# A change to a kernel

A Trainium2 kernel in raw Bass. Each change is traced through the code before it is run; then its result is given, and at the end why.

## The inputs

From the reference program:

~~~python
kernel_name = 'mk_seq_postln_d1_jaxref_r4_d1c03f'
~~~

The reference program's inputs, by name, type and shape:

~~~text
L0_attn_hidden_state: float32 [2, 1024, 512]
L0_attn_Wq: float32 [512, 512]
L0_attn_bq: float32 [512]
L0_attn_Wk: float32 [512, 128]
L0_attn_bk: float32 [128]
L0_attn_Wv: float32 [512, 128]
L0_attn_bv: float32 [128]
L0_attn_Wo: float32 [512, 512]
L0_attn_bo: float32 [512]
L0_ffn_gate_w: float32 [32, 512]
L0_ffn_w_gate_up: float32 [32, 512, 704]
L0_ffn_w_down: float32 [32, 352, 512]
L0_ffn_ws_gate_up: float32 [512, 1408]
L0_ffn_ws_down: float32 [704, 512]
~~~

## The kernel

This version passes the check below. Parts that the changes do not touch are left out, as marked.

~~~python
from contextlib import ExitStack
import concourse.bass as bass
from concourse import mybir
F32 = mybir.dt.float32
BF16 = mybir.dt.bfloat16
I32 = mybir.dt.int32
U32 = mybir.dt.uint32
ALU = mybir.AluOpType
ACT = mybir.ActivationFunctionType
AX = mybir.AxisListType
P = 128
NB, SEQ, H = 2, 1024, 512
T = NB * SEQ
HC = H // P
NH, NG, HD = 32, 8, 16
REP = NH // NG
KV = NG * HD
UNITS = NB * NG
QT = SEQ // P
BLK = 512
NBLK = T // BLK
BT = BLK // P
# ... lines 23 to 30 left out
E, K, G, TG = 32, 6, 8, 3
C = 96
SCALE = 16.0
I = 352
FT = [(0, 128), (128, 128), (256, 96)]
SI = 704
SFT = [(n * P, min(P, SI - n * P)) for n in range((SI + P - 1) // P)]
# ... lines 38 to 43 stand in the diff
def build(nc, x, Wq, bq, Wk, bk, Wv, bv, Wo, bo, gate_w, w_gate_up, w_down, ws_gate_up, ws_down, out):
    xf = x.rearrange("b s h -> (b s) h")
    of = out.rearrange("b s h -> (b s) h")
    q_parts = nc.dram_tensor("q_parts", (3, H, T), BF16).ap()
    k_parts = nc.dram_tensor("k_parts", (3, KV, T), BF16).ap()
    o_raw = nc.dram_tensor("o_raw", (UNITS, P, SEQ), F32).ap()
    inv_den = nc.dram_tensor("inv_den", (NB * NH, SEQ), F32).ap()
    x1_rows = nc.dram_tensor("x1_rows", (T, H), F32).ap()
    x1T_blocks = nc.dram_tensor("x1T_blocks", (NBLK, P, HC * BLK), F32).ap()
    total = nc.dram_tensor("total", (T + C, H), F32).ap()
    with ExitStack() as ctx:
        def sb(name, shape, dt, where=ctx):
            return where.enter_context(nc.sbuf_tensor(name, shape, dt))
        def sem(name):
            return ctx.enter_context(nc.semaphore(name))
        pair = [ctx.enter_context(nc.psum_tensor(f"pair{n}", [P, 1024], F32)) for n in range(4)]
        def bank(n):
            return pair[n // 2][:, (n % 2) * 512:(n % 2) * 512 + 512]
        ident = sb("ident", [P, P], F32)
        Wo_sb = sb("Wo_sb", [P, HC, H], F32)
        bo_bc = sb("bo_bc", [P, H], F32)
        gw_rows = sb("gw_rows", [E, H], F32)
        gwT = sb("gwT", [P, HC, E], F32)
        wsgu = sb("wsgu", [P, HC, 2 * SI], F32)
        wsd = sb("wsd", [P, NSF, H], F32)
        eps_col = sb("eps_col", [P, 1], F32)
# ... lines 70 to 114 left out
        before = sb("before", [P, P], BF16, st2)
# ... lines 116 to 130 left out
        pre1 = [sb(f"pre1_{k}", [P, H], F32, st3) for k in range(2)]
# ... lines 132 to 134 left out
        x1_out = [sb(f"x1_out{k}", [P, BT, H], F32, st3) for k in range(2)]
        x1T = [sb(f"x1T{k}", [P, HC, BLK], F32, st3) for k in range(2)]
        sb("room3", [P, ROOM3], F32, st3)
        num = [sb(f"num{k}", [P, HC, BLK], F32, st3) for k in range(2)]
        inv = [sb(f"inv{k}", [P, HC, BLK], F32, st3) for k in range(2)]
        x_res = [sb(f"x_res{k}", [P, BT, H], F32, st3) for k in range(2)]
# ... lines 141 to 143 left out
        wd = [sb(f"wd{k}", [P, len(FT), H], F32, st6) for k in range(2)]
        xg = [sb(f"xg{k}", [C, H], F32, st6) for k in range(GR)]
# ... lines 146 to 148 left out
        e_out = [sb(f"e_out{k}", [C, H], F32, st6) for k in range(2)]
        st4 = ExitStack()
        sx = [sb(f"sx{k}", [P, HC, BLK], F32, st4) for k in range(2)]
        sx_rows = sb("sx_rows", [P, BT, H], F32, st4)
        s_sig = [sb(f"s_sig{k}", [P, BLK], F32, st4) for k in range(2)]
        s_hid = sb("s_hid", [P, NSF, BLK], F32, st4)
        s_sum = [sb(f"s_sum{k}", [P, BT, H], F32, st4) for k in range(2)]
        st4.close()
        st7 = ExitStack()
        wgu += [sb(f"wgu{k}", [P, HC, 2 * I], F32, st7) for k in range(2, GR)]
# ... lines 159 to 169 stand in the diff
        w_loaded = sem("w_loaded")
        w2_loaded = sem("w2_loaded")
        consts_made = sem("consts_made")
        ones_made = sem("ones_made")
        pool_step = sem("pool_step")
        bias_ready = sem("bias_ready")
        x_loaded = [sem(f"x_loaded{k}") for k in range(2)]
        x_turned = sem("x_turned")
        xT_act = sem("xT_act")
        xT_dve = sem("xT_dve")
# ... lines 180 to 182 left out
        v_kept = sem("v_kept")
        part1 = sem("part1")
        full_ready = sem("full_ready")
# ... lines 186 to 189 left out
        gw_loaded = sem("gw_loaded")
        gw_turned = sem("gw_turned")
# ... lines 192 to 195 left out
        s_reduced = sem("s_reduced")
# ... lines 197 to 239 left out
        sx_loaded = [sem(f"sx_loaded{k}") for k in range(2)]
        sx1_loaded = sem("sx1_loaded")
        s_gate = sem("s_gate")
        s_up = sem("s_up")
        s_silu = sem("s_silu")
        s_hidden = sem("s_hidden")
# ... lines 246 to 254 left out
        gathered = [sem(f"gathered{k}") for k in range(GR)]
        xg_turned = sem("xg_turned")
        xgT_ready = sem("xgT_ready")
        e_up = sem("e_up")
        e_silu = sem("e_silu")
        e_hidden = sem("e_hidden")
# ... lines 261 to 273 stand in the diff
        JOBS = HC + 1
        def project_sync(sp):
            sp.dma_start(x_in[0][:], xf[0:BLK, :].rearrange("(t p) h -> p t h", p=P)).then_inc(x_loaded[0], 16)
            for dst, src in ((Wq_sb, Wq), (Wk_sb, Wk), (Wv_sb, Wv)):
                sp.dma_start(dst[:], src.rearrange("(c p) n -> p c n", p=P)).then_inc(w_loaded, 16)
            with nc.allow_non_contiguous_dma(reason="biases as columns"):
# ... lines 280 to 282 left out
            sp.dma_start(x_in[1][:], xf[BLK:2 * BLK, :].rearrange("(t p) h -> p t h", p=P)).then_inc(x_loaded[1], 16)
            sp.dma_start(gw_rows[:], gate_w).then_inc(gw_loaded, 16)
            sp.dma_start(Wo_sb[:], Wo.rearrange("(c p) n -> p c n", p=P)).then_inc(w2_loaded, 16)
            sp.dma_start(bo_bc[:], bo.rearrange("(a n) -> a n", a=1).broadcast_to([P, H])).then_inc(w2_loaded, 16)
            sp.dma_start(wsgu[:], ws_gate_up.rearrange("(c p) n -> p c n", p=P)).then_inc(w2_loaded, 16)
            full = SI // P
            sp.dma_start(wsd[:, 0:full, :],
                         ws_down[0:full * P, :].rearrange("(c p) n -> p c n", p=P)).then_inc(w2_loaded, 16)
            sp.dma_start(wsd[0:SI - full * P, full, :], ws_down[full * P:SI, :]).then_inc(w2_loaded, 16)
            for blk in range(NBLK):
                for j in range(JOBS):
                    m = JOBS * blk + j
                    sp.wait_ge(part3, m + 1)
                    tok = slice(blk * BLK, (blk + 1) * BLK)
                    dst = q_parts[:, j * P:(j + 1) * P, tok] if j < HC else k_parts[:, :, tok]
                    sp.dma_start(dst.rearrange("s p n -> p s n"), qk_split[m % 2][:]).then_inc(parts_stored[m % 2], 16)
                if blk == 2:
                    for k in range(2):
                        sp.wait_ge(parts_stored[k], 16 * (JOBS + 1))
                    load_unit(sp, 0, 0)
                    load_unit(sp, 1, 1)
                if blk + 2 < NBLK:
                    sp.wait_ge(x_turned, HC * (blk + 1))
                    rows = xf[(blk + 2) * BLK:(blk + 3) * BLK, :]
                    sp.dma_start(x_in[blk % 2][:], rows.rearrange("(t p) h -> p t h", p=P)).then_inc(x_loaded[blk % 2], 16)
        def project_pool(pool):
            nc.gpsimd.memset(ident[:], 0.0).then_inc(pool_step, 1)
# ... lines 310 to 313 left out
            nc.gpsimd.memset(eps_col[:], EPS).then_inc(consts_made, 1)
# ... lines 315 to 318 left out
            with pool.Fori(0, NB) as i:
                for m in range(2 * JOBS):
                    pool.wait_ge(rest_ready, 2 * JOBS * i + m + 3)
                    settle(pool)
                    nc.gpsimd.tensor_copy(qk_split[m % 2][:, 1, :], qk_rest[m % 2][:]).then_inc(part2, 1)
        def project_tensor(pe):
            pe.wait_ge(consts_made, 5)
            with pe.Fori(0, NB) as i:
                for k in range(2):
                    blk = 2 * i + k
                    pe.wait_ge(x_loaded[k], 16 * i + 16)
                    for c in range(HC):
                        pe.wait_ge(xT_act if c % 2 == 0 else xT_dve, 2 * blk + c // 2 + 1)
                        for t in range(BT):
                            last = nc.tensor.transpose(bank(c % 2)[:, t * P:(t + 1) * P],
                                                       x_in[k][:, t, c * P:(c + 1) * P], ident[:])
                        last.then_inc(x_turned, 1)
                    pe.wait_ge(w_loaded, 96)
                    pe.wait_ge(xT_act, 2 * blk + 3)
                    pe.wait_ge(xT_dve, 2 * blk + 3)
                    for j in range(JOBS):
                        pe.wait_ge(full_ready, JOBS * blk + j + 1)
                        w = Wq_sb[:, :, j * P:(j + 1) * P] if j < HC else Wk_sb[:]
                        for c in range(HC):
                            last = nc.tensor.matmul(bank(2 + j), w[:, c, :], xT[k][:, c, :], start=(c == 0), stop=(c == HC - 1))
                        last.then_inc(job_done, 1)
                    pe.wait_ge(v_kept, blk + 1)
                    for t in range(BT):
                        for c in range(HC):
                            last = nc.tensor.matmul(bank(7)[:, t * P:(t + 1) * P], xT[k][:, c, t * P:(t + 1) * P],
                                                    Wv_sb[:, c, :], start=(c == 0), stop=(c == HC - 1))
                    last.then_inc(v_done, 1)
        def project_scalar(act):
            act.sem_inc(xT_act, 1)
            act.sem_inc(full_ready, JOBS)
            act.wait_ge(bias_ready, 2)
            with act.Fori(0, NB) as i:
                for k in range(2):
                    blk = 2 * i + k
                    for c in (0, 2):
                        act.wait_ge(x_turned, HC * blk + c + 1)
                        act.wait_ge(v_done, blk + 1)
                        nc.scalar.activation(xT[k][:, c, :], bank(0), ACT.Copy).then_inc(xT_act, 1)
                    for j in range(JOBS):
                        m = JOBS * k + j
                        act.wait_ge(job_done, JOBS * blk + j + 1)
                        act.wait_ge(rest_ready, JOBS * blk + j + 1)
                        nc.scalar.activation(qk_full[m % 2][:], bank(2 + j), ACT.Identity, bias=bias_qk[:, j:j + 1],
                                             scale=HD ** -0.5 if j < HC else 1.0).then_inc(full_ready, 1)
                        act.wait_ge(full_ready, JOBS * blk + j + JOBS + 1)
                        act.wait_ge(parts_stored[m % 2], 16 * JOBS * i + 16 * (m // 2) + 16)
                        nc.scalar.activation(qk_split[m % 2][:, 0, :], qk_full[m % 2][:], ACT.Copy).then_inc(part1, 1)
        def project_vector(dve):
            dve.sem_inc(xT_dve, 1)
            dve.sem_inc(rest_ready, 2)
            nc.vector.memset(V_all[:], 1.0).then_inc(ones_made, 1)
            dve.wait_ge(w_loaded, 96)
            nc.vector.tensor_scalar(bias_qk[:, 0:HC], bias_in[:, 0:HC], HD ** -0.5, None, ALU.mult).then_inc(bias_ready, 1)
            nc.vector.tensor_copy(bias_qk[:, HC:HC + 1], bias_in[:, HC:HC + 1]).then_inc(bias_ready, 1)
            dve.sem_inc(v_kept, 1)
            dve.wait_ge(ones_made, 1)
            with dve.Fori(0, NB) as i:
                for k in range(2):
                    blk = 2 * i + k
                    for c in (1, 3):
                        dve.wait_ge(x_turned, HC * blk + c + 1)
                        dve.wait_ge(v_done, blk + 1)
                        nc.vector.tensor_copy(xT[k][:, c, :], bank(1)).then_inc(xT_dve, 1)
                    for j in range(JOBS):
                        m = JOBS * k + j
                        n = JOBS * blk + j
                        dve.wait_ge(part1, n + 1)
                        dve.wait_ge(full_ready, n + JOBS + 1)
                        nc.vector.tensor_tensor(qk_rest[m % 2][:], qk_full[m % 2][:], qk_split[m % 2][:, 0, :],
                                                ALU.subtract).then_inc(rest_ready, 1)
                        dve.wait_ge(rest_ready, n + 3)
                        dve.wait_ge(part2, n + 1)
                        nc.vector.tensor_tensor(qk_split[m % 2][:, 2, :], qk_rest[m % 2][:], qk_split[m % 2][:, 1, :],
                                                ALU.subtract).then_inc(part3, 1)
                    dve.wait_ge(v_done, blk + 3)
                    dst = V_all[:, bass.ds(i * NG, NG), k * BT:(k + 1) * BT, 0:HD].rearrange("p g t d -> p t g d")
                    nc.vector.tensor_tensor(dst, bank(7).rearrange("p (t g d) -> p t g d", t=BT, g=NG),
                                            bv_bc[:].rearrange("p (a g d) -> p a g d", a=1, g=NG).broadcast_to([P, BT, NG, HD]),
                                            ALU.add).then_inc(v_kept, 1)
            dve.wait_ge(gw_turned, 1)
            nc.vector.tensor_copy(gwT[:], bank(7)[:, 0:HC * E].rearrange("p (c e) -> p c e", c=HC)).then_inc(gw_ready, 1)
        def known(e, *which):
            return isinstance(e, int) and e in which
        def load_unit(sp, u, buf):
            b, g = u // NG, u % NG
            for s, (kp, qp) in enumerate(TERMS):
                rows = slice(s * HD, (s + 1) * HD)
                for qb in range(2):
                    sp.dma_start(Qa[buf][rows, qb, :, :],
                                 q_parts[qp, bass.ds(g * REP * HD, REP * HD), bass.ds(b * SEQ + qb * BLK, BLK)]
                                 .rearrange("(h d) n -> d h n", h=REP)).then_inc(qk_loaded[buf], 16)
                sp.dma_start(Ka[buf][rows, :], k_parts[kp, bass.ds(g * HD, HD), bass.ds(b * SEQ, SEQ)])\
                  .then_inc(qk_loaded[buf], 16)
        LOADS = 48 * len(TERMS)
        def by_units(eng, emit):
# ... lines 419 to 422 left out
            for u in range(13, UNITS):
                emit(u, u % 3, u // 3)
        def attend_sync(sp):
            for k in range(2):
                sp.wait_ge(parts_stored[k], 16 * (JOBS * NB + 1))
# ... lines 428 to 458 left out
        def attend_pool(pool):
            pool.sem_inc(max_ready, 2)
            pool.wait_ge(v_kept, NBLK + 1)
            def split_max(u, qb):
# ... lines 463 to 465 left out
                step = 3 * (2 * u + qb)
                nc.gpsimd.tensor_copy(max_split[qb][:, 0, :], max_full[qb][:]).then_inc(max_step, 1)
                pool.wait_ge(max_step, step + 1)
                settle(pool)
                nc.gpsimd.tensor_tensor(max_rest[:], max_full[qb][:], max_split[qb][:, 0, :], ALU.subtract).then_inc(max_step, 1)
                pool.wait_ge(max_step, step + 2)
                settle(pool)
                nc.gpsimd.tensor_copy(max_split[qb][:, 1, :], max_rest[:]).then_inc(max_step, 1)
                pool.wait_ge(max_step, step + 3)
                settle(pool)
                nc.gpsimd.tensor_tensor(max_split[qb][:, 2, :], max_rest[:], max_split[qb][:, 1, :],
                                        ALU.subtract).then_inc(max_ready, 1)
            def copy_V(u, k):
                nc.gpsimd.tensor_copy(V_unit[k][:].rearrange("p t d -> p (t d)"),
                                      V_all[:, bass.ds(u, 1), :, :].rearrange("p a t d -> p (a t d)")).then_inc(v_unit_ready, 1)
            for k in range(2):
                pool.sem_inc(max_rows[k], 48)
# ... lines 483 to 503 left out
        def score_half(pe, g, buf, n, half, round_):
            qb = n // NS
            n %= NS
            if half == 0:
                if n == 0 and qb == 0:
                    pe.wait_ge(qk_loaded[buf], LOADS * (round_ + 1))
                pe.wait_ge(s_reduced, NS * g + n + 1)
# ... lines 511 to 517 left out
        def turn_max(pe, g, qb, last=False):
            pe.wait_ge(s_reduced, NS * (g + 1) + (2 if last else 3))
            nc.tensor.transpose(pair[0][0:NS, 0:P], rowmax[qb][:], ident[:]).then_inc(max_turned, 1)
        def stream_half(pe, u, buf, round_, j):
# ... lines 522 to 524 left out
                score_half(pe, 2 * u + 1, buf, NS + NS - rest + i, j % 2, round_)
                return
            n = i - rest
            if j % 2 == 0 and n == 2:
                turn_max(pe, 2 * u + 1, 1)
            if j % 2 == 0 and n == NS + 2:
# ... lines 531 to 548 stand in the diff
                pe.wait_ge(exp_done, REP * (STEPS * u + s + 1))
                if s == 0:
                    pe.wait_ge(v_unit_ready, u + 1)
                if kt == 0 and not (known(u, 0) and s == 0):
                    pe.wait_ge(o_copied, 2 * u + qb)
                for h in range(REP):
                    last = nc.tensor.matmul(bank(7)[32 * h:32 * h + 32, :], V_unit[buf][:, kt, :],
                                            probs[s % 2][:, h, :], start=(kt == 0), stop=(kt == QT - 1),
                                            tile_position=(0, 32 * h))
                last.then_inc(pv_done, 1)
            def emit(u, buf, round_):
                first = known(u, 0)
                final = known(u, UNITS - 1)
                def st(s, h):
# ... lines 563 to 568 left out
                    mm = nc.tensor.matmul(bank(4 + (buf + n) % 3), Ka[buf][0:KM, kt * P:(kt + 1) * P],
# ... lines 570 to 574 left out
                for s in range(STEPS):
# ... lines 576 to 587 left out
                    if final and s == STEPS // 2 + LEAD - STEPS:
                        turn_max(pe, 2 * u + 1, 1, last=True)
            by_units(pe, emit)
            pv(UNITS - 1, STEPS - 1, (UNITS - 1) % 3)
        def attend_vector(dve):
            def maxima(g, qb, first=False):
                dve.wait_ge(max_turned, g + 1)
                for n in range(NS):
                    if n == 1 and not first:
                        keep_max(g - 1, 1 - qb)
                    dve.wait_ge(s_ready, NS * g + n + 1)
                    nc.vector.tensor_reduce(rowmax[qb][:, n:n + 1], pair[n % 2][:], AX.X, ALU.max).then_inc(s_reduced, 1)
            def keep_max(g, qb):
                dve.wait_ge(max_turned, g + 3)
                dve.wait_ge(max_ready, g + 1)
                nc.vector.tensor_copy(max_full[qb][:], pair[0][0:NS, 0:P]).then_inc(max_kept, 1)
            dve.sem_inc(s_reduced, 2)
            maxima(0, 0, True)
            with dve.Fori(0, UNITS - 3) as u:
                maxima(2 * u + 1, 1)
# ... lines 608 to 614 stand in the diff
            for qb in range(2):
                act.sem_inc(o_stored[qb], 16)
            def copy_o(u, qb):
                act.wait_ge(pv_done, STEPS * u + QT * (qb + 1))
                act.wait_ge(o_stored[qb], 16 * u + 16)
                nc.scalar.activation(o_sb[qb][:], bank(7), ACT.Copy).then_inc(o_copied, 1)
            def emit(u, buf, _):
                first = known(u, 0)
                for s in range(STEPS):
                    if not (first and s < 2):
                        act.wait_ge(pv_done, STEPS * u + s - 1)
                    for h in range(REP):
                        n = REP * s + h
                        act.wait_ge(st_ready, REP * STEPS * u + n + 1)
                        nc.scalar.activation(probs[s % 2][:, h, :], bank(4 + (buf + n) % 3), ACT.Exp).then_inc(exp_done, 1)
# ... lines 630 to 634 left out
            copy_o(UNITS - 1, 1)
# ... lines 636 to 645 left out
        def invert_den(dve, b):
            dve.wait_ge(den_loaded, 16 * (b + 1))
            nc.vector.reciprocal(den_c[b][:], den_c[b][:]).then_inc(den_inv, 1)
        def load_mix(sp, b, k):
# ... lines 650 to 652 left out
            for c in range(HC):
                rows = slice(b * NH + 8 * c, b * NH + 8 * c + 8)
                tok = slice(k * BLK, (k + 1) * BLK)
                sp.dma_start(num[k][:, c, :], heads[rows, 0:HD, tok]).then_inc(nd_loaded[k], 16)
# ... lines 657 to 669 left out
        def mix_piece(pool, b, i):
            k, i = i // (HC + BT), i % (HC + BT)
            if i < HC:
                pool.wait_ge(nd_loaded[k], ND * b + ND)
                nc.gpsimd.tensor_tensor(num[k][:, i, :], num[k][:, i, :], inv[k][:, i, :], ALU.mult).then_inc(mix_in, 1)
# ... lines 675 to 681 left out
        def mix_tensor(pe):
            pe.sem_inc(y_done, 2 * BT)
            pe.wait_ge(o_copied, 2 * UNITS)
            pe.wait_ge(gw_ready, 1)
            def project_tile(blk, k, t):
                pe.wait_ge(pre_done, BT * blk + t + 2 * BT - 1)
                for c in range(HC):
                    last = nc.tensor.matmul(bank(t % 2), num[k][:, c, t * P:(t + 1) * P], Wo_sb[:, c, :],
                                            start=(c == 0), stop=(c == HC - 1))
                last.then_inc(y_done, 1)
            def turn_tile(blk, k, t):
                pe.wait_ge(x1_done, BT * blk + t + 1)
                pe.wait_ge(x1T_kept, BT * blk + t + 1)
                for c in range(HC):
                    last = nc.tensor.transpose(bank(2 + t % 2)[:, c * P:(c + 1) * P], x1_out[k][:, t, c * P:(c + 1) * P], ident[:])
                last.then_inc(x1_turned, 1)
            def logit_tile(b, t):
# ... lines 699 to 701 left out
                for c in range(HC):
                    last = nc.tensor.matmul(bank(4)[:, t * E:(t + 1) * E], x1T[t // BT][:, c, t % BT * P:(t % BT + 1) * P],
                                            gwT[:, c, :], start=(c == 0), stop=(c == HC - 1))
                if t == 2 * BT - 1:
                    last.then_inc(logit_done, 1)
# ... lines 707 to 747 left out
        def mix_scalar(act):
# ... lines 749 to 753 left out
            with act.Fori(0, NB) as b:
                for k in range(2):
                    blk = 2 * b + k
                    def std(t):
                        n = BT * blk + t
                        act.wait_ge(mv_done, n + 1)
                        nc.scalar.activation(std1[t % 2][:, 0:1], mv1[t % 2][:, 1:2], ACT.Sqrt, bias=eps_col[:],
                                             scale=1.0).then_inc(std_done, 1)
# ... lines 762 to 779 left out
        def route_pool(pool):
# ... lines 781 to 803 left out
            pool.dma_start(total[T:T + C, :], zero_rows[:]).then_inc(spare_stored, 16)
        def route_vector(dve):
# ... lines 806 to 812 left out
            def choose(dst, values, width, nth, seg):
                for t in range(TT):
                    last = nc.vector.max(out=top8[:, t, :], in_=values[:, t, :])
# ... lines 816 to 873 left out
        def route_tensor(pe):
            pe.wait_ge(sel_ready, 1)
            chosen = sel_bf[:].rearrange("p t e -> p (t e)")
            nc.tensor.matmul(bank(7), all_ones[:], chosen, start=True, stop=True).then_inc(counts_done, 1)
            nc.tensor.matmul(bank(6), before[:], chosen, start=True, stop=True).then_inc(pos_done, 1)
        def shared_sync(sp):
            def load_T(blk):
                sp.wait_ge(s_up, NSF * blk + 1)
                sp.wait_ge(x1T_stored[blk % 2], 16 * (blk // 2) + 32)
                sp.dma_start(sx[blk % 2][:].rearrange("p c n -> p (c n)"), x1T_blocks[blk]).then_inc(sx_loaded[blk % 2], 16)
            def load_rows(blk):
                sp.wait_ge(s_added, BT * blk + BT)
                sp.dma_start(sx_rows[:], x1_rows[blk * BLK:(blk + 1) * BLK, :].rearrange("(t p) h -> p t h", p=P))\
                  .then_inc(sx1_loaded, 16)
            sp.wait_ge(mix_in, HC * NBLK)
            sp.wait_ge(pre_done, BT * (NBLK + 1))
# ... lines 890 to 898 left out
                load_wgu(sp, e, e)
                load_wd(sp, e, e)
            for blk in range(1, NBLK):
                if blk > 1:
                    load_T(blk)
                load_rows(blk)
# ... lines 905 to 924 stand in the diff
                    for f, (f0, fn) in enumerate(SFT):
                        last = nc.tensor.matmul(bank(4 + t % 2), s_hid[0:fn, f, t * P:(t + 1) * P], wsd[0:fn, f, :],
                                                start=(f == 0), stop=(f == NSF - 1))
                    last.then_inc(s_down, 1)
        def table_experts(step):
            n = SLOT_EXPERTS * (step - FIRST_TABLE_STEP)
            return range(n, n + SLOT_EXPERTS) if 0 <= n < E else ()
        TABLES_MADE = FIRST_TABLE_STEP + E // SLOT_EXPERTS
        def slot_table(pe, e):
            pe.wait_ge(hot_ready, e + 1)
            for t in range(TT):
                last = nc.tensor.matmul(bank(6)[0:C, 6 * e:6 * e + 6], onehot[e % 2][:, t, :], facts[:, e, t, :],
                                        start=(t == 0), stop=(t == TT - 1))
            last.then_inc(table_done, 1)
        def onehots(dve, e):
            dve.wait_ge(table_done, e + 1)
            col = slot_of[:, e, :].rearrange("p (t c) -> p t c", c=1)
            nc.vector.tensor_tensor(onehot[e % 2][:], iota_c[:], col.broadcast_to([P, TT, C]), ALU.is_equal)\
              .then_inc(hot_ready, 1)
        def shared_silu(act, blk, f):
            fn = SFT[f][1]
            act.wait_ge(s_gate, NSF * blk + f + 1)
            act.wait_ge(s_hidden, NSF * blk + f + 1)
            nc.scalar.activation(s_sig[f % 2][0:fn, :], bank(f % 2)[0:fn, :], ACT.Silu).then_inc(s_silu, 1)
        def shared_scalar(act):
            for blk in range(NBLK):
                for f in range(NSF):
# ... lines 952 to 954 left out
                act.dma_start(total[blk * BLK:(blk + 1) * BLK, :].rearrange("(t p) h -> p t h", p=P),
                              s_sum[blk % 2][:]).then_inc(s_stored[blk % 2], 16)
        def shared_hidden(dve, blk, f):
            fn = SFT[f][1]
            dve.wait_ge(s_silu, NSF * blk + f + 1)
            dve.wait_ge(s_up, NSF * blk + f + 2 * NSF + 1)
            if f == 0:
                dve.wait_ge(s_down, BT * blk + BT)
            nc.vector.tensor_tensor(s_hid[0:fn, f, :], s_sig[f % 2][0:fn, :], bank(2 + f % 2)[0:fn, :],
                                    ALU.mult).then_inc(s_hidden, 1)
        def shared_vector(dve):
            for blk in range(NBLK):
                k = blk % 2
                for f in range(NSF):
# ... lines 969 to 978 stand in the diff
                    dve.wait_ge(s_down, BT * blk + t + BT + 1)
                    nc.vector.tensor_tensor(s_sum[k][:, t, :], bank(4 + t % 2), sx_rows[:, t, :], ALU.add).then_inc(s_added, 1)
        def slot_rows(dve):
            dve.wait_ge(table_done, E + 2)
            nc.vector.tensor_copy(table[:], bank(6)[0:C, 0:6 * E].rearrange("p (e s) -> p e s", s=6)).then_inc(table_kept, 1)
# ... lines 984 to 991 left out
            link(nc.vector.scalar_tensor_tensor(out=slot_src[:], in0=table[:, :, 1], scalar=float(P), in1=table[:, :, 0],
                                                op0=ALU.mult, op1=ALU.add))
            link(nc.vector.tensor_copy(slot_src_i[:], slot_src[:]))
            link(nc.vector.tensor_scalar(table[:, :, 5], table[:, :, 5], -1.0, 1.0, ALU.mult, ALU.add))
            link(nc.vector.scalar_tensor_tensor(out=slot_src[:], in0=table[:, :, 5], scalar=spare_row[:, 0:1], in1=slot_src[:],
                                                op0=ALU.mult, op1=ALU.add))
            link(nc.vector.tensor_copy(slot_dst_i[:], slot_src[:]))
        SLOT_STEPS = 7
        def load_wgu(sp, e, k):
            src = w_gate_up[e] if isinstance(e, int) else w_gate_up[bass.ds(e, 1), :, :].rearrange("a k n -> (a k) n")
            sp.dma_start(wgu[k][:], src.rearrange("(c p) n -> p c n", p=P)).then_inc(wgu_loaded[k], 16)
        def load_wd(sp, e, k):
            src = w_down[e] if isinstance(e, int) else w_down[bass.ds(e, 1), :, :].rearrange("a k n -> (a k) n")
# ... lines 1005 to 1015 left out
        def experts_sync(sp):
# ... lines 1017 to 1025 left out
            sp.wait_ge(s_up, NSF * (NBLK + 2))
            sp.wait_ge(s_hidden, NSF * NBLK + 2)
# ... lines 1028 to 1075 left out
        def experts_tensor(pe):
            pe.wait_ge(s_added, TT + BT)
            pe.wait_ge(s_hidden, NSF * NBLK + 2)
            pe.wait_ge(table_kept, 1)
            def turn(e, k, r):
# ... lines 1081 to 1083 left out
                for c in range(HC):
                    last = nc.tensor.transpose(bank(0)[:, c * C:(c + 1) * C], xg[k][:, c * P:(c + 1) * P], ident[0:C, 0:C])
                last.then_inc(xg_turned, 1)
            def up(e, k, r):
# ... lines 1088 to 1091 left out
                for b0, off in ((1 + k % 2, 0), (3 + k % 2, I)):
                    for f, (f0, fn) in enumerate(FT):
                        for c in range(HC):
                            last = nc.tensor.matmul(bank(b0)[0:fn, f * C:(f + 1) * C], wgu[k][:, c, off + f0:off + f0 + fn],
                                                    xgT[k % 2][:, c, :], start=(c == 0), stop=(c == HC - 1))
                last.then_inc(e_up, 1)
            def down(e, k, r):
# ... lines 1099 to 1102 left out
                for f, (f0, fn) in enumerate(FT):
                    last = nc.tensor.matmul(bank(5 + k % 2)[0:C, :], e_hid[k % 2][0:fn, f, :], wd[k][0:fn, f, :],
                                            start=(f == 0), stop=(f == len(FT) - 1))
                last.then_inc(e_down, 1)
# ... lines 1107 to 1139 left out
        def experts_vector(dve):
            def hidden(e, k, r):
# ... lines 1142 to 1144 left out
                nc.vector.tensor_tensor(e_hid[k % 2][:, 0:2, :], e_sig[k % 2][:, 0:2, :],
                                        bank(3 + k % 2)[:, 0:2 * C].rearrange("p (f n) -> p f n", f=2),
                                        ALU.mult).then_inc(e_hidden, 1)
                nc.vector.tensor_tensor(e_hid[k % 2][0:FT[2][1], 2, :], e_sig[k % 2][0:FT[2][1], 2, :],
                                        bank(3 + k % 2)[0:FT[2][1], 2 * C:3 * C], ALU.mult).then_inc(e_hidden, 1)
            def scale(e, k, r):
# ... lines 1151 to 1153 left out
                    dve.wait_ge(scattered, 16 * (e - 1))
                nc.vector.tensor_scalar(e_out[k % 2][:], bank(5 + k % 2)[0:C, :], w_col[k][:, 0:1], None,
                                        ALU.mult).then_inc(e_scaled, 1)
            def emit(e, k, r):
                if not known(e, E - 1):
                    hidden(e + 1, (k + 1) % GR, r)
# ... lines 1160 to 1208 stand in the diff
            project_sync(sp)
            attend_sync(sp)
            mix_sync(sp)
            shared_sync(sp)
            experts_sync(sp)
            finish_sync(sp)
# ... lines 1215 to 1222 left out
        def _(pe):
            pe.sem_inc(v_done, 2)
            project_tensor(pe)
            attend_tensor(pe)
            pe.sem_inc(s_up, 2 * NSF)
            pe.sem_inc(s_down, BT)
            pe.sem_inc(table_done, 2)
# ... lines 1230 to 1233 left out
        def _(act):
            for k in range(2):
                act.sem_inc(parts_stored[k], 16)
# ... lines 1237 to 1244 left out
        def _(dve):
            project_vector(dve)
            attend_vector(dve)
            mix_vector(dve)
            dve.sem_inc(s_hidden, 2)
            dve.sem_inc(s_added, BT)
            for k in range(2):
                dve.sem_inc(s_stored[k], 16)
# ... lines 1253 to 1259 stand in the diff
        "L0_ffn_ws_down"]
def kernel(**inputs):
    import numpy as np
    import concourse.bacc as bacc
    from concourse.bass_utils import run_bass_kernel_spmd as run
    nc = bacc.Bacc("TRN2", target_bir_lowering=False, num_devices=1)
# ... lines 1266 to 1270 left out
    args.append(nc.dram_tensor("out_0", (NB, SEQ, H), F32, kind="ExternalOutput").ap())
    build(nc, *args)
    return run(nc, [arrays], core_ids=[0]).results[0]["out_0"]
~~~

## The check

Each version is built for the chip and then run in the instruction-level simulator with its race detector on. The run must end, and the outputs must be finite and agree with the reference within bounds. A version can fail by a data race, a semaphore race, a deadlock, NaN or inf, wrong values, a read of memory that it has not written, or a refusal by the build. The simulator fills memory that was never written with NaN and refuses most reads of bytes that still belong to an earlier tile.

## Change 1, to the kernel above

~~~diff
--- before.py
+++ after.py
@@ -38,6 +38,7 @@
 NSF = len(SFT)
 SLOT_EXPERTS = 2
 FIRST_TABLE_STEP = 4
+FP, FR = 2, 4
 EPS = 1e-5
 ROOM1, ROOM3 = 2048, 256
 GR = 4
@@ -159,11 +160,13 @@
         wd += [sb(f"wd{k}", [P, len(FT), H], F32, st7) for k in range(2, GR)]
         st7.close()
         st5 = ExitStack()
-        f_in = [sb(f"f_in{k}", [P, BT, H], F32, st5) for k in range(2)]
-        f_out = [sb(f"f_out{k}", [P, BT, H], F32, st5) for k in range(2)]
-        stats2 = [sb(f"stats2_{k}", [P, 6], F32, st5) for k in range(2)]
-        mv2 = [sb(f"mv2_{k}", [P, 2], F32, st5) for k in range(2)]
-        std2 = [sb(f"std2_{k}", [P, 2], F32, st5) for k in range(2)]
+        f_in = [sb(f"f_in{k}", [P, FP, H], F32, st5) for k in range(FR)]
+        f_out = [sb(f"f_out{k}", [P, FP, H], F32, st5) for k in range(FR)]
+        stats2 = [sb(f"stats2_{k}", [P, FP, 6], F32, st5) for k in range(2)]
+        mv2 = [sb(f"mv2_{k}", [P, FP, 2], F32, st5) for k in range(2)]
+        std2 = [sb(f"std2_{k}", [P, FP, 1], F32, st5) for k in range(2)]
+        inv2 = [sb(f"inv2_{k}", [P, FP, 1], F32, st5) for k in range(2)]
+        shift2 = [sb(f"shift2_{k}", [P, FP, 1], F32, st5) for k in range(2)]
         st5.close()
         st6.close()
         st2.close()
@@ -261,13 +264,15 @@
         e_down = sem("e_down")
         e_scaled = sem("e_scaled")
         scattered = sem("scattered")
-        f_loaded = [sem(f"f_loaded{k}") for k in range(2)]
+        f_loaded = [sem(f"f_loaded{k}") for k in range(FR)]
         f_stats = sem("f_stats")
         f_mv = sem("f_mv")
         f_std = sem("f_std")
         f_inv = sem("f_inv")
-        f_done = sem("f_done")
-        f_stored = [sem(f"f_stored{k}") for k in range(2)]
+        f_shift = sem("f_shift")
+        f_even = sem("f_even")
+        f_odd = sem("f_odd")
+        f_stored = [sem(f"f_stored{k}") for k in range(FR)]
         waited = {e.engine: sem(f"waited_{n}") for n, e in (("pool", nc.gpsimd), ("dve", nc.vector), ("sp", nc.sync))}
         def settle(eng):
             eng.sem_inc(waited[eng.engine], 1)
@@ -531,18 +536,22 @@
                 turn_max(pe, 2 * u + 2, 0)
             score_half(pe, 2 * u + 2 + n // NS, (buf + 1) % 3, n, j % 2, round_ + (buf + 1) // 3)
         def attend_tensor(pe):
-            pe.wait_ge(full_ready, JOBS * (NBLK + 1))
-            pe.wait_ge(v_kept, NBLK + 1)
-            pe.wait_ge(gw_loaded, 16)
-            for c in range(HC):
-                last = nc.tensor.transpose(bank(7)[:, c * E:(c + 1) * E], gw_rows[:, c * P:(c + 1) * P], ident[0:E, 0:E])
-            last.then_inc(gw_turned, 1)
+            pe.wait_ge(xT_act, 2 * NBLK + 1)
+            pe.wait_ge(xT_dve, 2 * NBLK + 1)
+            pe.wait_ge(full_ready, JOBS * NBLK + 2)
             pe.sem_inc(max_turned, 2)
             for n in range(S_PER_STEP * LEAD):
                 if n == NS + 2:
                     turn_max(pe, 0, 0)
                 for half in range(2):
                     score_half(pe, n // NS, 0, n, half, 0)
+                if n == 1:
+                    pe.wait_ge(v_kept, NBLK + 1)
+                    pe.wait_ge(gw_loaded, 16)
+                    for c in range(HC):
+                        last = nc.tensor.transpose(bank(7)[:, c * E:(c + 1) * E], gw_rows[:, c * P:(c + 1) * P], ident[0:E, 0:E])
+                    last.then_inc(gw_turned, 1)
+            pe.wait_ge(full_ready, JOBS * (NBLK + 1))
             pe.wait_ge(gw_ready, 1)
             def pv(u, s, buf):
                 qb, kt = s // QT, s % QT
@@ -608,7 +617,7 @@
                 maxima(2 * u + 2, 0)
             for g in range(2 * UNITS - 5, 2 * UNITS):
                 maxima(g, g % 2)
-                if g == 2 * UNITS - 5:
+                if g == 2 * UNITS - 4:
                     invert_den(dve, 0)
             keep_max(2 * UNITS - 1, 1)
         def attend_scalar(act):
@@ -905,20 +914,26 @@
         def shared_tensor(pe):
             pe.wait_ge(x1T_kept, TT + 2)
             pe.wait_ge(pre_done, TT + 2 * BT)
+            def gate_up(blk, f):
+                k = blk % 2
+                f0, fn = SFT[f]
+                if f == 0:
+                    pe.wait_ge(sx_loaded[k], 16 * (blk // 2) + 16)
+                pe.wait_ge(s_hidden, NSF * blk + f + 1)
+                for dst, off, done in ((bank(f % 2), 0, s_gate), (bank(2 + f % 2), SI, s_up)):
+                    for c in range(HC):
+                        last = nc.tensor.matmul(dst[0:fn, :], wsgu[:, c, off + f0:off + f0 + fn], sx[k][:, c, :],
+                                                start=(c == 0), stop=(c == HC - 1))
+                    last.then_inc(done, 1)
+                if blk == 0 and f == 1:
+                    route_tensor(pe)
+                for e in table_experts(NSF * blk + f):
+                    slot_table(pe, e)
             for blk in range(NBLK):
-                k = blk % 2
-                pe.wait_ge(sx_loaded[k], 16 * (blk // 2) + 16)
-                for f, (f0, fn) in enumerate(SFT):
-                    pe.wait_ge(s_hidden, NSF * blk + f + 1)
-                    for dst, off, done in ((bank(f % 2), 0, s_gate), (bank(2 + f % 2), SI, s_up)):
-                        for c in range(HC):
-                            last = nc.tensor.matmul(dst[0:fn, :], wsgu[:, c, off + f0:off + f0 + fn], sx[k][:, c, :],
-                                                    start=(c == 0), stop=(c == HC - 1))
-                        last.then_inc(done, 1)
-                    if blk == 0 and f == 0:
-                        route_tensor(pe)
-                    for e in table_experts(NSF * blk + f):
-                        slot_table(pe, e)
+                for f in range(0 if blk == 0 else 1, NSF):
+                    gate_up(blk, f)
+                if blk + 1 < NBLK:
+                    gate_up(blk + 1, 0)
                 pe.wait_ge(s_hidden, NSF * blk + NSF + 2)
                 for t in range(BT):
                     pe.wait_ge(s_added, BT * blk + t + BT - 1)
@@ -969,10 +984,13 @@
                     step = NSF * blk + f
                     if step == TABLES_MADE + 1:
                         slot_rows(dve)
-                    for e in table_experts(step + 1):
+                    for e in table_experts(step + 1) if f < NSF - 1 else ():
                         onehots(dve, e)
                     if step > 0:
                         shared_hidden(dve, blk, f)
+                    if f == NSF - 1:
+                        for e in table_experts(step + 1):
+                            onehots(dve, e)
                 dve.wait_ge(sx1_loaded, 16 * blk + 16)
                 dve.wait_ge(s_stored[k], 16 * (blk // 2) + 16)
                 for t in range(BT):
@@ -1160,49 +1178,66 @@
                 scale(e, k, r)
             hidden(0, 0, 0)
             by_rounds(dve, emit)
+        def piece_rows(a, n):
+            return a[bass.ds(n * (FP * P), FP * P), :].rearrange("(t p) h -> p t h", p=P)
         def finish_sync(sp):
             sp.wait_ge(scattered, 16 * E)
             sp.wait_ge(s_added, TT + BT)
             with sp.Fori(0, NB) as b:
-                for k in range(2):
-                    sp.wait_ge(f_done, 2 * BT * b + BT * k + BT)
-                    rows = bass.ds((2 * b + k) * BLK, BLK)
-                    sp.dma_start(f_in[k][:], total[rows, :].rearrange("(t p) h -> p t h", p=P)).then_inc(f_loaded[k], 16)
-            for k in range(2):
+                for k in range(FR):
+                    n = FR * b + k
+                    sp.wait_ge(f_even, n + 1)
+                    sp.wait_ge(f_odd, n + 1)
+                    sp.dma_start(f_in[k][:], piece_rows(total, n)).then_inc(f_loaded[k], 16)
+            for k in range(FR):
                 sp.wait_ge(f_stored[k], 16 * (NB + 1))
         def finish_vector(dve):
             with dve.Fori(0, NB) as b:
-                for k in range(2):
+                def stats(k):
+                    n = FR * b + k
                     dve.wait_ge(f_loaded[k], 16 * b + 16)
+                    for t in range(FP):
+                        nc.vector.bn_stats(stats2[k % 2][:, t, :], f_in[k][:, t, :]).then_inc(f_stats, 1)
+                    dve.wait_ge(f_stats, FP * n + FP)
+                    settle(dve)
+                    for t in range(FP):
+                        nc.vector.bn_aggr(mv2[k % 2][:, t, :], stats2[k % 2][:, t, :]).then_inc(f_mv, 1)
+                stats(0)
+                for k in range(FR):
+                    n = FR * b + k
+                    if k + 1 < FR:
+                        stats(k + 1)
+                    dve.wait_ge(f_std, n + 1)
+                    dve.wait_ge(f_odd, n + FR - 1)
+                    nc.vector.reciprocal(inv2[k % 2][:], std2[k % 2][:]).then_inc(f_inv, 1)
+                    dve.wait_ge(f_inv, n + 1)
+                    nc.vector.scalar_tensor_tensor(out=shift2[k % 2][:], in0=mv2[k % 2][:, :, 0:1], scalar=-1.0, in1=inv2[k % 2][:],
+                                                   op0=ALU.mult, op1=ALU.mult).then_inc(f_shift, 1)
                     dve.wait_ge(f_stored[k], 16 * b + 16)
-                    def stats(t):
-                        n = BT * (2 * b + k) + t
-                        nc.vector.bn_stats(stats2[t % 2][:], f_in[k][:, t, :]).then_inc(f_stats, 1)
-                        dve.wait_ge(f_stats, n + 1)
-                        settle(dve)
-                        nc.vector.bn_aggr(mv2[t % 2][:], stats2[t % 2][:]).then_inc(f_mv, 1)
-                    stats(0)
-                    for t in range(BT):
-                        n = BT * (2 * b + k) + t
-                        if t + 1 < BT:
-                            stats(t + 1)
-                        dve.wait_ge(f_std, n + 1)
-                        nc.vector.reciprocal(std2[t % 2][:, 1:2], std2[t % 2][:, 0:1]).then_inc(f_inv, 1)
-                        dve.wait_ge(f_inv, n + 1)
-                        nc.vector.tensor_scalar(f_out[k][:, t, :], f_in[k][:, t, :], mv2[t % 2][:, 0:1], std2[t % 2][:, 1:2],
-                                                ALU.subtract, ALU.mult).then_inc(f_done, 1)
+                    nc.vector.tensor_scalar(f_out[k][:, 0, :], f_in[k][:, 0, :], mv2[k % 2][:, 0, 0:1], inv2[k % 2][:, 0, :],
+                                            ALU.subtract, ALU.mult).then_inc(f_even, 1)
         def finish_scalar(act):
-            for k in range(2):
+            act.sem_inc(f_odd, FR)
+            for k in range(FR):
                 act.sem_inc(f_stored[k], 16)
             with act.Fori(0, NB) as b:
-                for k in range(2):
-                    for t in range(BT):
-                        act.wait_ge(f_mv, BT * (2 * b + k) + t + 1)
-                        nc.scalar.activation(std2[t % 2][:, 0:1], mv2[t % 2][:, 1:2], ACT.Sqrt, bias=eps_col[:],
-                                             scale=1.0).then_inc(f_std, 1)
-                    act.wait_ge(f_done, 2 * BT * b + BT * k + 3 * BT)
-                    rows = bass.ds((2 * b + k) * BLK, BLK)
-                    act.dma_start(of[rows, :].rearrange("(t p) h -> p t h", p=P), f_out[k][:]).then_inc(f_stored[k], 16)
+                def deviation(k):
+                    n = FR * b + k
+                    act.wait_ge(f_mv, FP * n + FP)
+                    nc.scalar.activation(std2[k % 2][:], mv2[k % 2][:, :, 1:2], ACT.Sqrt, bias=eps_col[:], scale=1.0)\
+                        .then_inc(f_std, 1)
+                deviation(0)
+                for k in range(FR):
+                    n = FR * b + k
+                    if k + 1 < FR:
+                        deviation(k + 1)
+                    act.wait_ge(f_shift, n + 1)
+                    act.wait_ge(f_stored[k], 16 * b + 16)
+                    nc.scalar.activation(f_out[k][:, 1, :], f_in[k][:, 1, :], ACT.Identity, bias=shift2[k % 2][:, 1, :],
+                                         scale=inv2[k % 2][:, 1, :]).then_inc(f_odd, 1)
+                    act.wait_ge(f_even, n + FR + 1)
+                    act.wait_ge(f_odd, n + FR + 1)
+                    act.dma_start(piece_rows(of, n), f_out[k][:]).then_inc(f_stored[k], 16)
         block = ctx.enter_context(nc.Block())
         @block.sync
         def _(sp):
@@ -1253,7 +1288,7 @@
             route_vector(dve)
             shared_vector(dve)
             experts_vector(dve)
-            dve.sem_inc(f_done, 2 * BT)
+            dve.sem_inc(f_even, FR)
             finish_vector(dve)
 _INS = ["L0_attn_hidden_state", "L0_attn_Wq", "L0_attn_bq", "L0_attn_Wk", "L0_attn_bk", "L0_attn_Wv", "L0_attn_bv",
         "L0_attn_Wo", "L0_attn_bo", "L0_ffn_gate_w", "L0_ffn_w_gate_up", "L0_ffn_w_down", "L0_ffn_ws_gate_up",
~~~

### Trace

**Step 1. The hunks in order.**
- Constants: `FP, FR = 2, 4`.
- st5: `f_in`, `f_out` become four buffers of `[P, 2, H]`. `stats2`, `mv2`, `std2` gain an FP axis. `inv2`, `shift2` are new.
- Semaphores: `f_loaded`, `f_stored` have four entries. `f_shift`, `f_even`, `f_odd` replace `f_done`.
- `attend_tensor`: the opening waits change. The transposes of `gw_rows` into bank 7 and the increment of `gw_turned` move inside the score loop, after n == 1. The full `full_ready` wait moves behind the loop.
- `attend_vector`: `invert_den(dve, 0)` runs one g later.
- `shared_tensor`: `gate_up(blk + 1, 0)` runs before the down matmuls of blk. `route_tensor` runs after f == 1.
- `shared_vector`: at f == 5 the onehots come after `shared_hidden`.
- The finish functions work on pieces of 256 rows, with the odd row tile normalised on ScalarE.
- The vector block presets `f_even` by FR.

**Step 2. Do the new opening waits protect banks 0 to 3?** NBLK = 4, JOBS = 5. `xT_act` is preset to 1 and gains 2 per block, so it ends at 9, and the wait is `2 * NBLK + 1` = 9. `xT_dve` counts the same way. Banks 0 and 1 have therefore been read out. `full_ready` is preset to 5; after jobs 0 and 1 of block 3 it is 5 + 15 + 2 = 22, and the wait is 5·4 + 2 = 22. Banks 2 and 3 are then free for `pair[1]`. Banks 4 to 6 are covered by `full_ready` ≥ 25 after the loop, and bank 7 by `v_kept` ≥ 5 (1 preset + 4). The bank arithmetic is right.

**Step 3. What does the first score need before it can issue?** In `score_half(pe, 0, 0, 0, 0, 0)`, half is 0, so PE runs `pe.wait_ge(qk_loaded[buf], LOADS * (round_ + 1))` and then `pe.wait_ge(s_reduced, NS * g + n + 1)`. With g = 0, n = 0 this is `s_reduced` ≥ 1. For n = 1 it is ≥ 2. The loads of unit 0 are issued by sync in `project_sync` at blk == 2 and need nothing from this stage, so `qk_loaded[0]` can fill. The question is who raises `s_reduced` to 1.

**Step 4. Who increments `s_reduced`?** Two printed places do: `dve.sem_inc(s_reduced, 2)` in `attend_vector`, and the `.then_inc(s_reduced, 1)` on each `tensor_reduce` in `maxima`. The order on the DVE queue is `project_vector(dve)`, then `attend_vector(dve)`. The tail of `project_vector` is printed whole and is untouched by the diff:
`dve.wait_ge(gw_turned, 1)`, then the `tensor_copy` of bank 7 into `gwT` with `gw_ready`. Only after that does DVE reach `dve.sem_inc(s_reduced, 2)`.

So DVE needs `gw_turned` ≥ 1 before it gives the preset of 2.

**Step 5. Who increments `gw_turned`?** Only `last.then_inc(gw_turned, 1)`, now under `if n == 1:` and behind both halves of n = 0 and n = 1. By hand:
- PE finishes projection, passes the opening waits, presets `max_turned` by 2 and enters n = 0. It stops at `s_reduced` ≥ 1, the value being 0.
- DVE finishes its last V addition and stops at `gw_turned` ≥ 1, the value being 0.
- PE cannot reach n == 1 without `s_reduced`, and DVE cannot reach the `sem_inc` without `gw_turned`.

Before the change, PE turned `gw_rows` first, so DVE was released before PE asked for `s_reduced`.

**Step 6. Could an unseen line preset `s_reduced` earlier?** Parts of the scalar block and of the lines around the tensor block are left out. The counts decide it. The last `turn_max` waits for `NS * (g + 1) + 2` with g = 31, after exactly 32·NS reductions. That equals all reductions plus a preset of 2. Another preset would let that transpose of `rowmax` go before the final reduce had written its column, and it would shift every `NS * g + n + 1` wait on `pair[n % 2]` too early. The printed 2 is the whole preset. The vector block also starts directly with `project_vector(dve)`, and that function has no gap in which an increment could hide. The cycle stands.

**Step 7. Does anything earlier fail?** Projection is unchanged. PE passes its opening waits with no new memory access before the blocked wait, so no race precedes the stop. The new st5 tiles: `f_in` and `f_out` keep their totals (4·2·2048 = 2·4·2048 bytes each), and only tens of bytes of small tiles are added, so space is no concern.

**Step 8. Shared stage, briefly.** `gate_up(1, 0)` waits for `s_hidden` ≥ 7, preset 2, so f = 0..4 of blk 0 must be hidden; DVE gives that without the down matmuls. `gate_up(2, 0)` needs `load_T(2)`, which follows `load_rows(1)`, needing `s_added` ≥ 8: 4 preset plus blk 0's 4. That is met. `gate_up(0, 1)` needs `s_hidden` ≥ 2, which is the preset. The onehots at f == 5 wait on `table_done`, preset by 2, and PE's matching `slot_table` calls follow in the same order. No cycle shows in the printed lines.

**Step 9. Finish stage, briefly.** Reusing `inv2`/`shift2` for piece n needs the odd tile of n − 2 done: 4 + (n − 2) + 1 = n + 3, and the wait is `n + FR - 1` = n + 3. Reloading `f_in[0]` at n = 4 needs `f_even` and `f_odd` ≥ 5, which is preset 4 plus piece 0. The store waits for `n + FR + 1` on both. `reciprocal` into `inv2` is followed by a wait on `f_inv`, and ScalarE reads `shift2` after `f_shift`. These closures hold. The left-out neighbours of `invert_den` cannot be judged, but its move only delays it by one g.

**Step 10. Weighing.** The one fault found is certain on every schedule, since both waits are unconditional and each stands in front of the other's only source. It is met at the first score after projection, long before the shared and finish stages. The forecast is that PE and DVE will wait on each other for ever and the run will end as a deadlock.

Verdict before the run: it deadlocks (chance of passing: 3 in 100).

### Result

The version deadlocked.

~~~text
DeadlockException: Deadlock detected!
simulate(): machine quiescent with 22 timeline(s) still parked — deadlock:
  core 0 I-151: parked on SemWait { wait: SyncWait { sync_type: semaphore, id: 134, ant_name: Some("max_ready"), wait_mode: sem_ge_imm, wait_value: Some(3), wait_reg: None }, receive_overhead_ns: 0 }
  core 0 I-1862: parked on SemWait { wait: SyncWait { sync_type: semaphore, id: 130, ant_name: Some("s_reduced"), wait_mode: sem_ge_imm, wait_value: Some(1), wait_reg: None }, receive_overhead_ns: 29 }
  core 0 I-6689: parked on SemWait { wait: SyncWait { sync_type: semaphore, id: 137, ant_name: Some("st_ready"), wait_mode: sem_ge_imm, wait_value: Some(1), wait_reg: None }, receive_overhead_ns: 8 }
[cut]
~~~

## Trying a fix

Steps 4 and 5 found this cycle. I-1862, parked on `s_reduced` at 1, is PE's first score; the `gw_turned` wait falls in the cut part. The waits on `st_ready` at 1 and `max_ready` at 3 are downstream. DVE's preset must come before its `gw_turned` wait.

~~~diff
--- before.py
+++ after.py
@@ -406,4 +406,5 @@
                                             bv_bc[:].rearrange("p (a g d) -> p a g d", a=1, g=NG).broadcast_to([P, BT, NG, HD]),
                                             ALU.add).then_inc(v_kept, 1)
+            dve.sem_inc(s_reduced, 2)
             dve.wait_ge(gw_turned, 1)
             nc.vector.tensor_copy(gwT[:], bank(7)[:, 0:HC * E].rearrange("p (c e) -> p c e", c=HC)).then_inc(gw_ready, 1)
@@ -611,5 +612,4 @@
                 dve.wait_ge(max_ready, g + 1)
                 nc.vector.tensor_copy(max_full[qb][:], pair[0][0:NS, 0:P]).then_inc(max_kept, 1)
-            dve.sem_inc(s_reduced, 2)
             maxima(0, 0, True)
             with dve.Fori(0, UNITS - 3) as u:
~~~

The preset of 2 admits scores 0 and 1, after which PE turns `gw_rows` and releases DVE; score 2 then waits for the first reduction. The total stays unchanged. Banks 0 to 3 remain guarded by `xT_act`, `xT_dve` and `full_ready`, and bank 7 by `v_kept`. The remaining risk is a later fault in the shared or finish stage, or in left-out lines; the printed counts there close, so passing is likely. Chance of passing: 87 in 100.

The patched version passed the check.

The pass confirms that the cycle is gone and that no later stage fails the check; the patched version was not run on a chip. The patch cures the fault and keeps the total preset at 2. It gives up part of the possible overlap: the 2 still stands behind DVE's subtractions for the last jobs and its last V addition in queue order.

## Why change 1 failed

The rule comes from the code: two in-order instruction streams whose unmet waits each stand before increments that the other cannot do without never go on. Before the change, PE raised `gw_turned` before it asked for any score, and that protected the same DVE lines. A chip would hang too (not run); the Trainium skill's page "Debugging Trainium Hangs" lists unsatisfiable semaphore waits as a cause.

The trace in hindsight. The forecast of the trace was right, and steps 3 to 5 decided it; the message confirms the PE half. Step 6 argued past left-out lines that 2 is the whole preset; the patched version, which moves that 2 and adds nothing, agrees. Its pass, with the bank waits of step 2 and the shared and finish stages of steps 8 and 9 unchanged, settles those doubts for the check. Step 9 left the neighbours of `invert_den` open because they are not printed; that pass covers them too.

To carry over. When a block that raises a semaphore is moved behind a wait on the same engine, list what other engines can do only after that semaphore rises, directly or through a further engine, starting increments included, and check that the wait now in front can reach its count without any of it. In the patched version DVE's reductions still raise `s_reduced` after its wait for `gw_turned`, but scores 0 and 1 need only the preset.
